# A change to a kernel

A Trainium2 kernel in raw Bass. Each change is traced through the code before it is run; then its result is given, and at the end why.

## The inputs

From the reference program:

~~~python
kernel_name = 'mk_dlrm_tower_d1_rec_r8_072e66'
~~~

The reference program's inputs, by name, type and shape:

~~~text
dense_ctx: float32 [1024, 16]
ids: int32 [1024, 32]
tbl_0: float32 [125000, 16]
tbl_1: float32 [12500, 16]
tbl_2: float32 [1250, 16]
tbl_3: float32 [1000, 16]
tbl_4: float32 [1250, 16]
tbl_5: float32 [125000, 16]
tbl_6: float32 [12500, 16]
tbl_7: float32 [1250, 16]
tbl_8: float32 [1250, 16]
tbl_9: float32 [1000, 16]
tbl_10: float32 [1250, 16]
tbl_11: float32 [12500, 16]
tbl_12: float32 [125000, 16]
tbl_13: float32 [1250, 16]
tbl_14: float32 [12500, 16]
tbl_15: float32 [12500, 16]
tbl_16: float32 [12500, 16]
tbl_17: float32 [1000, 16]
tbl_18: float32 [1250, 16]
tbl_19: float32 [1250, 16]
tbl_20: float32 [1000, 16]
tbl_21: float32 [1000, 16]
tbl_22: float32 [1250, 16]
tbl_23: float32 [1000, 16]
tbl_24: float32 [12500, 16]
tbl_25: float32 [125000, 16]
tbl_26: float32 [1000, 16]
tbl_27: float32 [12500, 16]
tbl_28: float32 [1000, 16]
tbl_29: float32 [1000, 16]
tbl_30: float32 [1000, 16]
tbl_31: float32 [12500, 16]
W_top1: float32 [208, 512]
b_top1: float32 [512]
W_top2: float32 [512, 256]
b_top2: float32 [256]
W_top3: float32 [256, 1]
L0_rec_W0: float32 [32, 32, 64]
L0_rec_W1: float32 [32, 64, 64]
L0_rec_W2: float32 [32, 64, 64]
~~~

## The kernel

This version passes the check below. Parts that the changes do not touch are left out, as marked.

~~~python
from contextlib import ExitStack
import concourse.bass as bass
from concourse import mybir
F32 = mybir.dt.float32
I32 = mybir.dt.int32
ALU = mybir.AluOpType
ACT = mybir.ActivationFunctionType
# ... lines 8 to 14 stand in the diff
NAT, SWP = 0, 1
def cin_tower(nc, dense_t, ids, tables, w0, w1, w2, wt1, bt1, wt2, bt2, wt3, out):
    DENSE, B = dense_t.shape
    M, H, K = w0.shape
    D = tables[0].shape[1]
    TILES = B // P
    HALVES = 2
    ND = D // HALVES
    N = ND * P
    NH = N // 2
    ROW = D * P
    CH = M // 4
    PAIRS = CH // 2
    CH0 = (M // 2) * M // P
    PAIRS0 = CH0 // 2
    EXTRA = P // (M // 2)
    NE = N // EXTRA
    F1 = wt1.shape[1]
# ... lines 33 to 38 stand in the diff
    def pool_pairs(b):
        return (3,) if b == 0 else (0, 1, 2)
    def l1_phases(b):
        return (NAT, SWP) if b == 0 else (SWP, NAT)
    def l1_dve(b):
        return [(v, j) for v in l1_phases(b) for j in range(PAIRS) if not (v == NAT and j in pool_pairs(b))]
    def l2_dve():
        return [(v, j) for v in (NAT, SWP) for j in range(PAIRS)]
    def l1_order(b):
        if b == 0:
            return [(NAT, 0), (NAT, 1), (NAT, 2), (SWP, 0), (SWP, 1), (SWP, 2), (NAT, 3), (SWP, 3)]
        return [(NAT, 0), (NAT, 1), (SWP, 0), (NAT, 2), (SWP, 1), (SWP, 2), (SWP, 3), (NAT, 3)]
    z_before = {}
    count = 0
    for i in range(PAIRS0):
        z_before[0, 0, i] = count
# ... lines 55 to 66 left out
    zp_before = {}
# ... lines 68 to 72 left out
    def l1_phase_end(b, v):
        return max(z_before[1, b, w, j] for w, j in l1_dve(b) if w == v) + 1
    def l0_end(b):
        return z_before[0, b, PAIRS0 - 1] + 1
    def l2_phase_end(b, v):
# ... lines 78 to 89 stand in the diff
        def ps(name, shape):
            return ctx.enter_context(nc.psum_tensor(name, shape, F32))
        def sem(name):
            return ctx.enter_context(nc.semaphore(name))
        x0t = nc.dram_tensor("x0t", [TILES * 2 * M, ROW], F32, kind="Internal")
        w0h = nc.dram_tensor("w0h", [M * 2 * H, K], F32, kind="Internal")
        w0m = nc.dram_tensor("w0m", [2 * M * H, K], F32, kind="Internal")
        x0b = [sb(f"x0b_{s}", [P, CH, N]) for s in range(HALVES)]
        x0_rep = sb("x0_rep", [P, N])
        x0_rot = sb("x0_rot", [P, CH0, N])
        x0_lo = sb("x0_lo", [P, NE])
        x0_hi = sb("x0_hi", [P, NE])
        z_dve = sb("z_dve", [P, Z_SLOTS, 2, N])
# ... lines 103 to 109 stand in the diff
        w_symb = z_pool[:, 0, 0, 0:CH0 * K].rearrange("p (c k) -> p c k", k=K)
        diag_scale = sb("diag_scale", [P, 1])
        extra_mask = sb("extra_mask", [P, EXTRA])
        w_ex = sb("w_ex", [P, K])
        w_exb = sb("w_exb", [P, K])
# ... lines 115 to 117 left out
        wt1_in = [z_pool[0:wt1_rows[i], 1, i, 0:F1] for i in range(2)]
        wt2_in = z_pool[:, 2, 0, 0:JC1 * F2].rearrange("p (c j) -> p c j", j=F2)
        wt1_s = [sb(f"wt1_{i}", [wt1_rows[i], JC1, P]) for i in range(2)]
        wt2_s = sb("wt2_s", [P, JC1, JC2, P])
        wt3_s = sb("wt3_s", [P, JC2])
# ... lines 123 to 129 stand in the diff
        h2 = sb("h2", [P, JC2, P])
        y_row = sb("y_row", [1, P])
        acc = [ps(f"acc{i}", [P, NH]) for i in range(3)]
        xq = [ps(f"xq{i}", [P, N]) for i in range(2)]
        psm = ps("psm", [P, 512])
        ids_in = sem("ids_in")
        dense_in = sem("dense_in")
# ... lines 137 to 142 left out
        x0b_in = [[sem(f"x0b_in_{s}_{half}") for half in range(2)] for s in range(HALVES)]
        rep_in = sem("rep_in")
        rot_in = [sem(f"rot_in_{i}") for i in range(PAIRS0)]
        ext_in = sem("ext_in")
        x0t0_written = [sem(f"x0t0_written_{g}") for g in range(GRP)]
        x0t_written = sem("x0t_written")
        out_written = sem("out_written")
# ... lines 150 to 156 stand in the diff
        mask_ready = sem("mask_ready")
        w_summed = sem("w_summed")
        w_ready = sem("w_ready")
        z_made = sem("z_made")
        z_used = sem("z_used")
        zp_made = sem("zp_made")
        zp_used = sem("zp_used")
        ze_made = sem("ze_made")
        ze_used = sem("ze_used")
        x1_ready = [sem("x1_nat_ready"), sem("x1_swp_ready")]
        x2_ready = [sem("x2_nat_ready"), sem("x2_swp_ready")]
        rep_ready = sem("rep_ready")
        xs_ready = sem("xs_ready")
        zacc_set = [sem(f"zacc{l}_set") for l in range(3)]
        zacc_added = [sem(f"zacc{l}_added") for l in range(3)]
        z_summed = sem("z_summed")
        zsum_ready = sem("zsum_ready")
        h1_done = sem("h1_done")
        h1_relu = sem("h1_relu")
        h2_done = sem("h2_done")
# ... lines 177 to 236 stand in the diff
                    for r in range(4):
                        sp.dma_start(w_cin[l][Q * r:Q * r + Q, v, :, :],
                                     bass.AP(w.tensor, r * K * K + (r + v) % 2 * Q * K,
                                             [[K, Q], [4 * K * K, CH], [1, K]])).then_inc(w_in, 16)
            load_dense(0)
# ... lines 242 to 283 stand in the diff
                nc.gpsimd.tensor_tensor(z_pool[:, k % ZP_SLOTS, :, :], x0b[b % 2][:, 2 * j:2 * j + 2, :],
                                        xs[:, :].unsqueeze(1).broadcast_to([P, 2, N]), ALU.mult).then_inc(zp_made, 1)
            def extra(b):
                pool.wait_ge(ext_in, 32 * (b + 1))
                if b > 0:
                    pool.wait_ge(ze_used, b)
                nc.gpsimd.tensor_tensor(z_extra[:, :], x0_lo[:, :], x0_hi[:, :], ALU.mult).then_inc(ze_made, 1)
# ... lines 291 to 299 left out
            gather_later(GATHER_FIRST - 6, GATHER_FIRST)
            pool.wait_ge(w_summed, 2)
            pool.wait_ge(mlp_ordered, 3)
            for b in range(BLOCKS):
# ... lines 304 to 343 stand in the diff
            nc.vector.tensor_reduce(extra_mask[:, :], ident[:, :].rearrange("p (m e) -> p e m", e=EXTRA),
                                    AXIS_X, ALU.add).then_inc(mask_ready, 1)
            nc.vector.tensor_tensor(sel[:, :], ident[:, 0:K], ident[:, K:2 * K], ALU.add).then_inc(mask_ready, 1)
            dve.wait_ge(mask_ready, 3)
            nc.vector.tensor_scalar(diag_scale[:, :], diag_scale[:, :], -0.5, 1.0, ALU.mult, ALU.add).then_inc(mask_ready, 1)
            dve.wait_ge(w0_in, (3 + CH0) * 16)
            nc.vector.tensor_tensor(w_ex[:, :], w_ex[:, :], w_exb[:, :], ALU.add).then_inc(w_summed, 1)
            nc.vector.tensor_tensor(w_sym[:, :, :], w_sym[:, :, :], w_symb[:, :, :], ALU.add).then_inc(w_summed, 1)
            dve.wait_ge(w_summed, 2)
            dve.wait_ge(mask_ready, 4)
            nc.vector.tensor_scalar(w_sym[:, 0, :], w_sym[:, 0, :], diag_scale[:, 0:1], None, ALU.mult).then_inc(w_ready, 1)
            nc.vector.tensor_tensor(w_extra[:, :, :], w_ex[:, :].unsqueeze(1).broadcast_to([P, EXTRA, K]),
# ... lines 356 to 377 stand in the diff
                for half in range(2):
                    for side in range(2):
                        ins = nc.scalar.activation(out_tile[K * half:K * half + K, NH * side:NH * side + NH],
                                                   acc[l][K * side:K * side + K, :], ACT.Relu)
                ins.then_inc(ready, 1)
            def spread_swp(out_tile, l, ready):
                for r in range(4):
                    for side in range(2):
                        row = K * side + (r + 1) % 2 * Q
# ... lines 387 to 429 stand in the diff
                                          [[P, P], [P * P, g1 - g0], [1, P]]),
                                  emb_t[:, g0:g1, :]).then_inc(written, 16)
            def move_first_tile(g0, g1):
                for g in range(g0, g1):
                    act.wait_ge(emb_transposed, g + 1)
                    ins = nc.scalar.copy(emb_t[:, g, :], psm[:, P * g:P * g + P])
# ... lines 436 to 451 stand in the diff
                nc.scalar.copy(zsum[1][0:K, :], psm[0:K, P:2 * P]).then_inc(zsum_ready, 1)
            def h1_out(t):
                act.wait_ge(h1_done, t + 1)
                for jc in range(JC1):
                    nc.scalar.activation(h1[:, jc, :], psm[:, P * jc:P * jc + P], ACT.Relu,
                                         bias=bt1_s[:, jc:jc + 1]).then_inc(h1_relu, 1)
            def h2_out(t):
                act.wait_ge(h2_done, t + 1)
                for jc in range(JC2):
                    ins = nc.scalar.activation(h2[:, jc, :], psm[:, P * jc:P * jc + P], ACT.Relu,
                                               bias=bt2_s[:, jc:jc + 1])
# ... lines 463 to 473 stand in the diff
                act.dma_start(bass.AP(w0m, rep0 * M * H * K, [[H * K, M], [1, H * K]]),
                              w0.rearrange("m h k -> m (h k)")).then_inc(w0_copied, 16)
            act.wait_ge(w0_copied, 64)
            act.dma_start(w_ex[:, :], bass.AP(w0h, (M // 2) * K,
                                              [[(2 * H + 1) * K, M // 2], [0, EXTRA], [1, K]])).then_inc(w0_in, 16)
            act.dma_start(w_exb[:, :], bass.AP(w0m, (M // 2) * H * K,
                                               [[(H + 1) * K, M // 2], [0, EXTRA], [1, K]])).then_inc(w0_in, 16)
            act.dma_start(w_sym[:, :, :],
                          bass.AP(w0h, 0, [[(2 * H + 1) * K, M], [CH0 * K, 4], [1, CH0 * K]])).then_inc(w0_in, 16)
# ... lines 483 to 493 left out
            for i in range(2):
                nc.scalar.copy(wt1_s[i][:, :, :],
                               wt1_in[i].rearrange("p (f c) -> p c f", c=JC1)).then_inc(mlp_ordered, 1)
# ... lines 497 to 555 stand in the diff
                        ins = nc.tensor.matmul(acc[l][K * side:K * side + K, :], weights[c],
# ... lines 557 to 618 stand in the diff
                                               start=i == 0, stop=i == 1)
# ... lines 620 to 626 stand in the diff
                                               h1[:, c, :], start=c == 0, stop=c == JC1 - 1)
# ... lines 628 to 634 stand in the diff
                ins.then_inc(y_done, 1)
            def keep_warm(n):
# ... lines 637 to 674 stand in the diff
            mlp3(TILES - 1)
N_TABLES = 32
def kernel(**inputs):
# ... lines 678 to 683 left out
    def dram(name, transposed=False):
        a = _np.ascontiguousarray(_np.asarray(inputs[name]).T if transposed else inputs[name])
        arrays[f"in_{name}_dram"] = a
        return nc.dram_tensor(f"in_{name}_dram", a.shape, _mybir.dt.from_np(a.dtype), kind="ExternalInput").ap()
    tables = [dram(f"tbl_{f}") for f in range(N_TABLES)]
# ... lines 689 to 693 left out
~~~

## The check

Each version is built for the chip and then run in the instruction-level simulator with its race detector on. The run must end, and the outputs must be finite and agree with the reference within bounds. A version can fail by a data race, a semaphore race, a deadlock, NaN or inf, wrong values, a read of memory that it has not written, or a refusal by the build. The simulator fills memory that was never written with NaN and refuses most reads of bytes that still belong to an earlier tile. The race detector takes semaphore waits and drains, with what follows from them, as order. Queue order serves between TensorE's matmuls and transposes, except in the row-tile case below; on another engine it does not order a compute instruction's write after an earlier compute instruction's read, whatever the distance. It also counts as data races, when nothing orders them, two engines on one PSUM bank and 32-partition quadrant, reads included; two matmuls from different row tiles of one tiling mode into one bank and quadrant; and two Pool instructions in which different Q7 cores both read or both write the same 16 partitions, the cores being counted from each operand's start partition. A wait on an engine's compute instruction covers its earlier compute instructions. Most reads of SBUF or PSUM bytes last written under another tensor's name are refused, padding included.

## Change 1, to the kernel above

~~~diff
--- before.py
+++ after.py
@@ -8,7 +8,7 @@
 AXIS_X = mybir.AxisListType.X
 P = 128
 Q = 32
-GATHER_FIRST, GATHER_BLOCK = 22, 20
+GATHER_FIRST, GATHER_SECOND, GATHER_BLOCK = 22, 26, 16
 Z_SLOTS = 5
 ZP_SLOTS = 3
 WARM_L0, WARM_FIRST_X = 7, 5
@@ -33,6 +33,7 @@
     F2 = wt2.shape[1]
     JC1, JC2 = F1 // P, F2 // P
     GRP = M * D // P
+    HG, HM, HALF = GRP // 2, M // 2, GRP // 2 * P
     BLOCKS = TILES * HALVES
     LAST = BLOCKS - 1
     assert M == 32 and K == 64 and HALVES == 2
@@ -78,12 +79,15 @@
         return z_before[2, b, v, PAIRS - 1] + 1
     def zp_end(b):
         return zp_before[b, pool_pairs(b)[-1]] + 1
-    ps_steps = [("T", 0)]
-    for b in range(BLOCKS):
-        t = b // 2
-        names = [("Z", t - 1), ("T", t + 1), ("M1", t - 1)] if b % 2 == 0 else [("M2", t - 1), ("M3", t - 1)]
-        ps_steps += [(name, tile) for name, tile in names if 0 <= tile < TILES]
-    ps_steps += [(name, TILES - 1) for name in ("Z", "M1", "M2", "M3")]
+    PER_TILE = z_before[2, 5, NAT, 0] - z_before[2, 3, NAT, 0]
+    ZP_PER_TILE = zp_before[4, 0] - zp_before[2, 0]
+    assert PER_TILE % Z_SLOTS == 0 and ZP_PER_TILE % ZP_SLOTS == 0
+    def blk(t, k):
+        return 2 * t + k if isinstance(t, int) else 2 + k
+    def since(t, per_tile):
+        return 0 if isinstance(t, int) else per_tile * (t - 1)
+    def is_last(t, k):
+        return isinstance(t, int) and 2 * t + k == LAST
     with ExitStack() as ctx:
         def sb(name, shape, dt=F32):
             return ctx.enter_context(nc.sbuf_tensor(name, shape, dt))
@@ -103,7 +107,8 @@
         z_pool = sb("z_pool", [P, ZP_SLOTS, 2, N])
         z_extra = sb("z_extra", [P, NE])
         xs = sb("xs", [P, N])
-        zacc = [[sb(f"zacc{l}_{i}", [P, NH]) for i in range(2)] for l in range(3)]
+        zrelu = [sb(f"zrelu{l}", [P, NH]) for l in range(3)]
+        zacc = [sb(f"zacc{l}", [P, NH]) for l in range(3)]
         zsum = [sb("zsum01", [2 * K, P]), sb("zsum2_dense", [K + DENSE, P])]
         sel = sb("sel", [P, K])
         w_sym = sb("w_sym", [P, CH0, K])
@@ -123,7 +128,7 @@
         bt1_s = sb("bt1_s", [P, JC1])
         bt2_s = sb("bt2_s", [P, JC2])
         ids_all = sb("ids_all", [P, TILES, M], I32)
-        emb = [sb(f"emb{i}", [P, M * D]) for i in range(2)]
+        emb = sb("emb", [P, M * D])
         emb_t = sb("emb_t", [P, GRP, P])
         ident = sb("ident", [P, P])
         h1 = sb("h1", [P, JC1, P])
@@ -150,7 +155,7 @@
         ident_zeroed = sem("ident_zeroed")
         ident_ready = sem("ident_ready")
         gathered0 = [sem(f"gathered0_{g}") for g in range(GRP)]
-        gathered = [sem(f"gathered_{i}") for i in range(2)]
+        gathered = [sem(f"gathered_half{i}") for i in range(2)]
         emb_transposed = sem("emb_transposed")
         emb0_copied = sem("emb0_copied")
         emb_copied = sem("emb_copied")
@@ -177,60 +182,71 @@
         h2_relu = sem("h2_relu")
         y_done = sem("y_done")
         y_copied = sem("y_copied")
-        def x0b_ready(b, j):
-            s, half = b % 2, j // 2
+        def x0b_ready(t, s, j):
             first = 2 * 4 * 16 if s == 0 else 4 * 16
-            return x0b_in[s][half], first + 4 * 16 * (b // 2)
-        def bank(phase):
-            return xq[phase % 2]
-        def acc_done(l, b):
+            return x0b_in[s][j // 2], 4 * 16 * t + first
+        def bank(k, i):
+            return xq[(k + i) % 2]
+        def l1_made(t, k, v):
+            return z_made, l1_phase_end(blk(t, k), v) + since(t, PER_TILE)
+        def l0_made(t, k):
+            return z_made, l0_end(blk(t, k)) + since(t, PER_TILE)
+        def l2_made(t, k, v):
+            return z_made, l2_phase_end(blk(t, k), v) + since(t, PER_TILE)
+        def pool_made(t, k):
+            return zp_made, zp_end(blk(t, k)) + since(t, ZP_PER_TILE)
+        def acc_done(l, t, k):
             if l == 0:
-                return ze_used, b + 1
+                return ze_used, 2 * t + k + 1
+            b = blk(t, k)
             if l == 1:
                 v, j = l1_order(b)[-1]
-                return z_used, z_before[1, b, v, j] + 1
-            return z_used, l2_phase_end(b, SWP)
-        def ps_step_read(i):
-            name, t = ps_steps[i]
-            if name == "T":
-                return (emb0_copied, GRP) if t == 0 else (emb_copied, t)
-            if name == "Z":
-                return zsum_ready, t + 1
-            if name == "M1":
-                return h1_relu, JC1 * (t + 1)
-            if name == "M2":
-                return h2_relu, t + 1
-            return y_copied, t + 1
+                return z_used, z_before[1, b, v, j] + 1 + since(t, PER_TILE)
+            return z_used, l2_phase_end(b, SWP) + since(t, PER_TILE)
         block = ctx.enter_context(nc.Block())
         @block.sync
         def _(sp):
-            def x0_rows(b, row, dims, col=0):
-                t, s = b // 2, b % 2
-                return bass.AP(x0t, t * (2 * M * ROW) + (row * ROW + s * N + col), dims)
-            def load_x0b(b, c0, c1):
+            def x0_rows(t, s, row, dims):
+                return bass.AP(x0t, t * (2 * M * ROW) + (row * ROW + s * N), dims)
+            def load_x0b(t, s, c0, c1):
                 for r in range(4):
-                    sp.dma_start(x0b[b % 2][Q * r:Q * r + Q, c0:c1, :],
-                                 x0_rows(b, r + 4 * c0, [[0, Q], [4 * ROW, c1 - c0], [1, N]])
-                                 ).then_inc(x0b_in[b % 2][c0 // (CH // 2)], 16)
-            def load_l0(b):
-                sp.dma_start(x0_rep[:, :], x0_rows(b, 0, [[ROW, M], [0, 4], [1, N]])).then_inc(rep_in, 16)
+                    sp.dma_start(x0b[s][Q * r:Q * r + Q, c0:c1, :],
+                                 x0_rows(t, s, r + 4 * c0, [[0, Q], [4 * ROW, c1 - c0], [1, N]])
+                                 ).then_inc(x0b_in[s][c0 // (CH // 2)], 16)
+            def load_l0(t, s):
+                sp.dma_start(x0_rep[:, :], x0_rows(t, s, 0, [[ROW, M], [0, 4], [1, N]])).then_inc(rep_in, 16)
                 for c in range(CH0):
-                    sp.dma_start(x0_rot[:, c, :], x0_rows(b, c, [[ROW, M], [CH0 * ROW, 4], [1, N]])
+                    sp.dma_start(x0_rot[:, c, :], x0_rows(t, s, c, [[ROW, M], [CH0 * ROW, 4], [1, N]])
                                  ).then_inc(rot_in[c // 2], 16)
                 sp.dma_start(x0_lo[:, :],
-                             x0_rows(b, 0, [[ROW, M // 2], [NE, EXTRA], [1, NE]])).then_inc(ext_in, 16)
+                             x0_rows(t, s, 0, [[ROW, M // 2], [NE, EXTRA], [1, NE]])).then_inc(ext_in, 16)
                 sp.dma_start(x0_hi[:, :],
-                             x0_rows(b, M // 2, [[ROW, M // 2], [NE, EXTRA], [1, NE]])).then_inc(ext_in, 16)
-            def wait_x0t(t):
-                if t == 0:
-                    for g in range(GRP):
-                        sp.wait_ge(x0t0_written[g], 32)
-                else:
-                    sp.wait_ge(x0t_written, 32 * t)
+                             x0_rows(t, s, M // 2, [[ROW, M // 2], [NE, EXTRA], [1, NE]])).then_inc(ext_in, 16)
             def load_dense(t):
-                if t > 0:
+                sp.dma_start(zsum[1][K:K + DENSE, :],
+                             bass.AP(dense_t.tensor, t * P, [[B, DENSE], [1, P]])).then_inc(dense_in, 16)
+            def body(t):
+                first_tile, last_tile = isinstance(t, int) and t == 0, isinstance(t, int) and t == TILES - 1
+                for k in range(2):
+                    if not is_last(t, k):
+                        if not (first_tile and k == 0):
+                            sp.wait_ge(*l2_made(t, k - 1, SWP))
+                            sp.wait_ge(*pool_made(t, k - 1))
+                        for half in range(2):
+                            load_x0b(t + k, 1 - k, CH // 2 * half, CH // 2 * (half + 1))
+                    if first_tile and k == 0:
+                        sp.wait_ge(*l0_made(0, 0))
+                        sp.wait_ge(ze_made, 1)
+                        load_l0(0, 1)
+                    if not last_tile:
+                        if k == 0:
+                            sp.wait_ge(x0t_written, 64 * (t + 1))
+                        sp.wait_ge(*l0_made(t, k + 1))
+                        sp.wait_ge(ze_made, 2 * t + k + 2)
+                        load_l0(t + 1, k)
+                if not first_tile:
                     sp.wait_ge(h1_done, t)
-                sp.dma_start(zsum[1][K:K + DENSE, :], bass.AP(dense_t.tensor, t * P, [[B, DENSE], [1, P]])).then_inc(dense_in, 16)
+                    load_dense(t)
             sp.dma_start(ids_all[:, :, :], ids.rearrange("(t p) f -> p t f", p=P)).then_inc(ids_in, 16)
             for l, (w, w_in) in enumerate(((w1, w1_in), (w2, w2_in))):
                 for v in (NAT, SWP):
@@ -242,42 +258,26 @@
             for g in range(GRP):
                 sp.wait_ge(x0t0_written[g], 32)
                 if g == GRP - 1:
-                    load_l0(0)
-                load_x0b(0, 2 * g, 2 * g + 2)
-            for b in range(BLOCKS):
-                if b < LAST:
-                    wait_x0t((b + 1) // 2)
-                    if b > 0:
-                        sp.wait_ge(z_made, l2_phase_end(b - 1, SWP))
-                        sp.wait_ge(zp_made, zp_end(b - 1))
-                    load_x0b(b + 1, 0, CH // 2)
-                    load_x0b(b + 1, CH // 2, CH)
-                if b == 0:
-                    sp.wait_ge(z_made, l0_end(0))
-                    sp.wait_ge(ze_made, 1)
-                    load_l0(1)
-                if b < LAST - 1:
-                    wait_x0t((b + 2) // 2)
-                    sp.wait_ge(z_made, l0_end(b + 1))
-                    sp.wait_ge(ze_made, b + 2)
-                    load_l0(b + 2)
-                if b % 2 == 1 and b > 1:
-                    load_dense(b // 2)
+                    load_l0(0, 0)
+                load_x0b(0, 0, 2 * g, 2 * g + 2)
+            body(0)
+            for t in range(1, TILES):
+                body(t)
             sp.wait_ge(out_written, 16 * TILES)
         @block.gpsimd
         def _(pool):
             def gather(t, f, done):
                 nc.gpsimd.indirect_dma_start(
-                    out=emb[t % 2][:, D * f:D * f + D], out_offset=None, in_=tables[f],
+                    out=emb[:, D * f:D * f + D], out_offset=None, in_=tables[f],
                     in_offset=bass.IndirectOffsetOnAxis(ap=ids_all[:, t, f:f + 1], axis=0)).then_inc(done, 16)
             def gather_later(i0, i1):
                 for i in range(i0, min(i1, (TILES - 1) * M)):
                     t, f = 1 + i // M, i % M
-                    if f == 0 and t > 1:
-                        pool.wait_ge(emb_transposed, GRP * (t - 1))
-                    gather(t, f, gathered[t % 2])
+                    if f % HM == 0:
+                        pool.wait_ge(emb_transposed, GRP * (t - 1) + HG * (f // HM + 1))
+                    gather(t, f, gathered[f // HM])
             def multiply(b, j):
-                pool.wait_ge(*x0b_ready(b, j))
+                pool.wait_ge(*x0b_ready(b // 2, b % 2, j))
                 k = zp_before[b, j]
                 if k >= ZP_SLOTS:
                     pool.wait_ge(zp_used, k + 1 - ZP_SLOTS)
@@ -304,40 +304,60 @@
                 pool.wait_ge(xs_ready, b + 1)
                 for j in pool_pairs(b):
                     multiply(b, j)
-                g = GATHER_FIRST + GATHER_BLOCK * b
-                gather_later(g, g + GATHER_BLOCK // 2)
+                n = GATHER_SECOND if b == 0 else GATHER_BLOCK
+                g = GATHER_FIRST if b == 0 else GATHER_FIRST + GATHER_SECOND + GATHER_BLOCK * (b - 1)
+                gather_later(g, g + n // 2)
                 if b < LAST:
                     extra(b + 1)
-                gather_later(g + GATHER_BLOCK // 2, g + GATHER_BLOCK)
+                gather_later(g + n // 2, g + n)
         @block.vector
         def _(dve):
-            def product(k, in0, in1):
-                if k >= Z_SLOTS:
-                    dve.wait_ge(z_used, k + 1 - Z_SLOTS)
-                nc.vector.tensor_tensor(z_dve[:, k % Z_SLOTS, :, :], in0.unsqueeze(1).broadcast_to([P, 2, N]), in1,
+            def product(base, t, in0, in1):
+                if not isinstance(t, int) or base >= Z_SLOTS:
+                    dve.wait_ge(z_used, base + 1 - Z_SLOTS + since(t, PER_TILE))
+                nc.vector.tensor_tensor(z_dve[:, base % Z_SLOTS, :, :], in0.unsqueeze(1).broadcast_to([P, 2, N]), in1,
                                         ALU.mult).then_inc(z_made, 1)
-            def cin_pair(l, b, v, j, phase):
-                dve.wait_ge(*x0b_ready(b, j))
-                dve.wait_ge((x1_ready if l == 1 else x2_ready)[v], b + 1)
-                product(z_before[l, b, v, j], bank(phase)[:, :], x0b[b % 2][:, 2 * j:2 * j + 2, :])
-            def layer0(b, in0):
+            def cin_pair(l, t, k, v, j, i):
+                dve.wait_ge(*x0b_ready(t, k, j))
+                dve.wait_ge((x1_ready if l == 1 else x2_ready)[v], 2 * t + k + 1)
+                product(z_before[l, blk(t, k), v, j], t, bank(k, i)[:, :], x0b[k][:, 2 * j:2 * j + 2, :])
+            def layer0(t, k, in0):
                 for i in range(PAIRS0):
-                    dve.wait_ge(rot_in[i], 32 * (b + 1))
-                    product(z_before[0, b, i], in0, x0_rot[:, 2 * i:2 * i + 2, :])
-            def add_relu(l, b):
-                t = b // 2
-                dve.wait_ge(*acc_done(l, b))
+                    dve.wait_ge(rot_in[i], 32 * (2 * t + k + 1))
+                    product(z_before[0, blk(t, k), i], t, in0, x0_rot[:, 2 * i:2 * i + 2, :])
+            def add_relu(l, t):
+                dve.wait_ge(*acc_done(l, t, 1))
                 dve.wait_ge(zacc_set[l], t + 1)
                 if l == 0:
-                    dve.wait_ge(xs_ready, b + 1)
-                    dve.wait_ge(x1_ready[NAT], b + 1)
-                    dve.wait_ge(x1_ready[SWP], b + 1)
+                    dve.wait_ge(xs_ready, 2 * t + 2)
+                    dve.wait_ge(x1_ready[NAT], 2 * t + 2)
+                    dve.wait_ge(x1_ready[SWP], 2 * t + 2)
+                    if not (isinstance(t, int) and t == 0):
+                        dve.wait_ge(z_summed, t)
                 if l == 1:
-                    dve.wait_ge(x2_ready[NAT], b + 1)
-                    dve.wait_ge(x2_ready[SWP], b + 1)
-                z = zacc[l][t % 2]
-                nc.vector.scalar_tensor_tensor(z[:, :], acc[l][:, :], 0.0, z[:, :], ALU.max,
+                    dve.wait_ge(x2_ready[NAT], 2 * t + 2)
+                    dve.wait_ge(x2_ready[SWP], 2 * t + 2)
+                nc.vector.scalar_tensor_tensor(zacc[l][:, :], acc[l][:, :], 0.0, zrelu[l][:, :], ALU.max,
                                                ALU.add).then_inc(zacc_added[l], 1)
+            def body(t):
+                first_tile = isinstance(t, int) and t == 0
+                for k in range(2):
+                    for i, (v, j) in enumerate(l1_dve(blk(t, k))):
+                        cin_pair(1, t, k, v, j, l1_phases(blk(t, k)).index(v))
+                        if k == 0 and i == 1 and first_tile is False:
+                            dve.wait_ge(z_used, l2_phase_end(blk(t, -1), SWP) + since(t, PER_TILE))
+                            dve.wait_ge(zacc_set[2], t)
+                            nc.vector.scalar_tensor_tensor(zacc[2][:, :], acc[2][:, :], 0.0, zrelu[2][:, :], ALU.max,
+                                                           ALU.add).then_inc(zacc_added[2], 1)
+                        if k == 1 and i == 4:
+                            add_relu(0, t)
+                    if not is_last(t, k):
+                        dve.wait_ge(rep_ready, 2 * t + k + 1)
+                        layer0(t, k + 1, bank(k, 2)[:, :])
+                    for i, (v, j) in enumerate(l2_dve()):
+                        cin_pair(2, t, k, v, j, 3 + v)
+                        if k == 1 and i == 4:
+                            add_relu(1, t)
             dve.wait_ge(ident_ready, 1)
             nc.vector.tensor_reduce(diag_scale[:, :], ident[:, :].rearrange("p (m q) -> p m q", q=4)[:, :, 0],
                                     AXIS_X, ALU.add).then_inc(mask_ready, 1)
@@ -356,22 +376,13 @@
                                     extra_mask[:, :].unsqueeze(2).broadcast_to([P, EXTRA, K]),
                                     ALU.mult).then_inc(w_ready, 1)
             dve.wait_ge(rep_in, 16)
-            layer0(0, x0_rep[:, :])
-            for b in range(BLOCKS):
-                for i, (v, j) in enumerate(l1_dve(b)):
-                    cin_pair(1, b, v, j, 5 * b + l1_phases(b).index(v))
-                    if b > 0 and b % 2 == 0 and i == 1:
-                        add_relu(2, b - 1)
-                    if b % 2 == 1 and i == 4:
-                        add_relu(0, b)
-                if b < LAST:
-                    dve.wait_ge(rep_ready, b + 1)
-                    layer0(b + 1, bank(5 * b + 2)[:, :])
-                for i, (v, j) in enumerate(l2_dve()):
-                    cin_pair(2, b, v, j, 5 * b + 3 + v)
-                    if b % 2 == 1 and i == 4:
-                        add_relu(1, b)
-            add_relu(2, LAST)
+            layer0(0, 0, x0_rep[:, :])
+            body(0)
+            with dve.Fori(1, TILES - 2) as t:
+                body(t)
+            body(TILES - 2)
+            body(TILES - 1)
+            add_relu(2, TILES - 1)
         @block.scalar
         def _(act):
             def spread_nat(out_tile, l, ready):
@@ -387,43 +398,40 @@
                         ins = nc.scalar.activation(out_tile[Q * r:Q * r + Q, NH * side:NH * side + NH],
                                                    acc[l][row:row + Q, :], ACT.Relu)
                 ins.then_inc(ready, 1)
-            def x1_nat(b):
-                act.wait_ge(*acc_done(0, b))
-                if b > 0:
-                    act.wait_ge(z_made, l2_phase_end(b - 1, SWP))
-                spread_nat(bank(5 * b + l1_phases(b).index(NAT)), 0, x1_ready[NAT])
-            def x1_swp(b):
-                act.wait_ge(*acc_done(0, b))
-                if b > 0:
-                    act.wait_ge(z_made, l2_phase_end(b - 1, NAT))
-                spread_swp(bank(5 * b + l1_phases(b).index(SWP)), 0, x1_ready[SWP])
-            def x1_pool(b):
-                act.wait_ge(*acc_done(0, b))
-                if b > 0:
-                    act.wait_ge(zp_made, zp_end(b - 1))
+            def x1_nat(t, k):
+                act.wait_ge(*acc_done(0, t, k))
+                if blk(t, k) > 0:
+                    act.wait_ge(*l2_made(t, k - 1, SWP))
+                spread_nat(bank(k, l1_phases(blk(t, k)).index(NAT)), 0, x1_ready[NAT])
+            def x1_swp(t, k):
+                act.wait_ge(*acc_done(0, t, k))
+                if blk(t, k) > 0:
+                    act.wait_ge(*l2_made(t, k - 1, NAT))
+                spread_swp(bank(k, l1_phases(blk(t, k)).index(SWP)), 0, x1_ready[SWP])
+            def x1_pool(t, k):
+                act.wait_ge(*acc_done(0, t, k))
+                if blk(t, k) > 0:
+                    act.wait_ge(*pool_made(t, k - 1))
                 spread_nat(xs, 0, xs_ready)
-            def x2_nat(b):
-                act.wait_ge(*acc_done(1, b))
-                act.wait_ge(z_made, l1_phase_end(b, l1_phases(b)[1]))
-                spread_nat(bank(5 * b + 3), 1, x2_ready[NAT])
-            def x2_swp(b):
-                act.wait_ge(*acc_done(1, b))
-                if b < LAST:
-                    act.wait_ge(z_made, l0_end(b + 1))
-                spread_swp(bank(5 * b + 4), 1, x2_ready[SWP])
-            def rep(b):
-                act.wait_ge(rep_in, 16 * (b + 1))
-                act.wait_ge(z_made, l1_phase_end(b - 1, l1_phases(b - 1)[0]))
+            def x2_nat(t, k):
+                act.wait_ge(*acc_done(1, t, k))
+                act.wait_ge(*l1_made(t, k, l1_phases(blk(t, k))[1]))
+                spread_nat(bank(k, 3), 1, x2_ready[NAT])
+            def x2_swp(t, k):
+                act.wait_ge(*acc_done(1, t, k))
+                if not is_last(t, k):
+                    act.wait_ge(*l0_made(t, k + 1))
+                spread_swp(bank(k, 4), 1, x2_ready[SWP])
+            def rep(t, k):
+                act.wait_ge(rep_in, 16 * (2 * t + k + 1))
+                act.wait_ge(*l1_made(t, k - 1, l1_phases(blk(t, k - 1))[0]))
                 for side in range(2):
-                    ins = nc.scalar.copy(bank(5 * (b - 1) + 2)[:, NH * side:NH * side + NH],
+                    ins = nc.scalar.copy(bank(k - 1, 2)[:, NH * side:NH * side + NH],
                                          x0_rep[:, NH * side:NH * side + NH])
                 ins.then_inc(rep_ready, 1)
-            def set_relu(l, b):
-                t = b // 2
-                act.wait_ge(*acc_done(l, b))
-                if t > 1:
-                    act.wait_ge(z_summed, t - 1)
-                nc.scalar.activation(zacc[l][t % 2][:, :], acc[l][:, :], ACT.Relu).then_inc(zacc_set[l], 1)
+            def set_relu(l, t, k):
+                act.wait_ge(*acc_done(l, t, k))
+                nc.scalar.activation(zrelu[l][:, :], acc[l][:, :], ACT.Relu).then_inc(zacc_set[l], 1)
             def write_x0t(t, g0, g1, written):
                 for rep_ in range(2):
                     act.dma_start(bass.AP(x0t, t * (2 * M * ROW) + (rep_ * M * ROW + g0 * P * P),
@@ -436,16 +444,18 @@
                     ins.then_inc(emb0_copied, 1)
                     act.wait_ge(emb0_copied, g + 1)
                     write_x0t(0, g, g + 1, x0t0_written[g])
-            def move_tile(t):
-                if t == 1:
-                    for g in range(GRP):
-                        act.wait_ge(x0t0_written[g], 32)
-                else:
-                    act.wait_ge(x0t_written, 32 * (t - 1))
-                act.wait_ge(emb_transposed, GRP * (t + 1))
-                nc.scalar.copy(emb_t[:, :, :], psm[:, :].rearrange("p (g b) -> p g b", g=GRP)).then_inc(emb_copied, 1)
-                act.wait_ge(emb_copied, t)
-                write_x0t(t, 0, GRP, x0t_written)
+            def move_half(t, h):
+                if h == 0:
+                    if isinstance(t, int) and t == 1:
+                        for g in range(GRP):
+                            act.wait_ge(x0t0_written[g], 32)
+                    else:
+                        act.wait_ge(x0t_written, 64 * (t - 1))
+                act.wait_ge(emb_transposed, GRP * t + HG * (h + 1))
+                nc.scalar.copy(emb_t[:, HG * h:HG * h + HG, :],
+                               psm[:, HALF:2 * HALF].rearrange("p (g b) -> p g b", g=HG)).then_inc(emb_copied, 1)
+                act.wait_ge(emb_copied, 2 * (t - 1) + h + 1)
+                write_x0t(t, HG * h, HG * h + HG, x0t_written)
             def zsum_out(t):
                 act.wait_ge(z_summed, t + 1)
                 nc.scalar.copy(zsum[0][:, :], psm[:, 0:P])
@@ -463,11 +473,48 @@
                 ins.then_inc(h2_relu, 1)
             def y_out(t):
                 act.wait_ge(y_done, t + 1)
-                if t > 0:
+                if not (isinstance(t, int) and t == 0):
                     act.wait_ge(out_written, 16 * t)
                 nc.scalar.copy(y_row[0:1, :], psm[0:1, 0:P]).then_inc(y_copied, 1)
                 act.wait_ge(y_copied, t + 1)
                 act.dma_start(bass.AP(out.tensor, t * P, [[P, 1], [1, P]]), y_row[0:1, :]).then_inc(out_written, 16)
+            def body(t):
+                first_tile, last_tile = isinstance(t, int) and t == 0, isinstance(t, int) and t == TILES - 1
+                more = not isinstance(t, int) or t + 2 < TILES
+                for k in range(2):
+                    last = is_last(t, k)
+                    if k == 0 and first_tile:
+                        move_half(1, 0)
+                    elif k == 0 and not last_tile:
+                        move_half(t + 1, 1)
+                    x2_nat(t, k)
+                    x2_swp(t, k)
+                    if not last:
+                        x1_pool(t, k + 1)
+                    if k == 0:
+                        if not first_tile:
+                            zsum_out(t - 1)
+                        set_relu(1, t, 0)
+                    elif not first_tile:
+                        h2_out(t - 1)
+                    if not last:
+                        x1_swp(t, k + 1)
+                        if k == 1:
+                            set_relu(0, t, 2)
+                    if k == 0 and first_tile:
+                        move_half(1, 1)
+                    if k == 1 and more:
+                        move_half(t + 2, 0)
+                    if k == 1 and not first_tile:
+                        y_out(t - 1)
+                    if not last:
+                        x1_nat(t, k + 1)
+                    if k == 0:
+                        set_relu(2, t, 0)
+                        if not first_tile:
+                            h1_out(t - 1)
+                    if not last_tile:
+                        rep(t, k + 2)
             for rep0 in range(2):
                 act.dma_start(bass.AP(w0h, rep0 * H * K, [[2 * H * K, M], [1, H * K]]),
                               w0.rearrange("m h k -> m (h k)")).then_inc(w0_copied, 16)
@@ -497,59 +544,36 @@
             nc.scalar.copy(wt2_s[:, :, :, :],
                            wt2_in.rearrange("p c (f j) -> p c j f", j=JC2)).then_inc(mlp_ordered, 1)
             move_first_tile(1, GRP)
-            x1_nat(0)
-            x1_swp(0)
-            x1_pool(0)
-            set_relu(0, 0)
-            rep(1)
-            for b in range(BLOCKS):
-                t, even = b // 2, b % 2 == 0
-                x2_nat(b)
-                x2_swp(b)
-                if b < LAST:
-                    x1_pool(b + 1)
-                if even:
-                    if t > 0:
-                        zsum_out(t - 1)
-                    set_relu(1, b)
-                    if t < TILES - 1:
-                        move_tile(t + 1)
-                elif t > 0:
-                    h2_out(t - 1)
-                if b < LAST:
-                    x1_swp(b + 1)
-                    if not even:
-                        set_relu(0, b + 1)
-                if not even and t > 0:
-                    y_out(t - 1)
-                if b < LAST:
-                    x1_nat(b + 1)
-                if even:
-                    set_relu(2, b)
-                    if t > 0:
-                        h1_out(t - 1)
-                if b < LAST - 1:
-                    rep(b + 2)
+            x1_nat(0, 0)
+            x1_swp(0, 0)
+            x1_pool(0, 0)
+            set_relu(0, 0, 0)
+            rep(0, 1)
+            body(0)
+            with act.Fori(1, TILES - 2) as t:
+                body(t)
+            body(TILES - 2)
+            body(TILES - 1)
             zsum_out(TILES - 1)
             h1_out(TILES - 1)
             h2_out(TILES - 1)
             y_out(TILES - 1)
         @block.tensor
         def _(pe):
-            def claim(l, b):
-                if b == 0:
+            def claim(l, t, k):
+                if blk(t, k) == 0:
                     return
                 if l == 0:
-                    pe.wait_ge(xs_ready, b)
-                    pe.wait_ge(x1_ready[NAT], b)
-                    pe.wait_ge(x1_ready[SWP], b)
+                    pe.wait_ge(xs_ready, 2 * t + k)
+                    pe.wait_ge(x1_ready[NAT], 2 * t + k)
+                    pe.wait_ge(x1_ready[SWP], 2 * t + k)
                 if l == 1:
-                    pe.wait_ge(x2_ready[NAT], b)
-                    pe.wait_ge(x2_ready[SWP], b)
-                if (b - 1) % 2 == 0:
-                    pe.wait_ge(zacc_set[l], (b - 1) // 2 + 1)
+                    pe.wait_ge(x2_ready[NAT], 2 * t + k)
+                    pe.wait_ge(x2_ready[SWP], 2 * t + k)
+                if k == 1:
+                    pe.wait_ge(zacc_set[l], t + 1)
                 else:
-                    pe.wait_ge(zacc_added[l], (b - 1) // 2 + 1)
+                    pe.wait_ge(zacc_added[l], t + k // 2)
             def pair(l, z, weights, start, stop):
                 for c in range(2):
                     for side in range(2):
@@ -557,62 +581,63 @@
                                                z[:, c, NH * side:NH * side + NH],
                                                start=start and c == 0, stop=stop and c == 1)
                 return ins
-            def layer0(b):
-                claim(0, b)
+            def layer0(t, k):
+                claim(0, t, k)
                 for i in range(PAIRS0):
-                    k = z_before[0, b, i]
-                    pe.wait_ge(z_made, k + 1)
-                    pair(0, z_dve[:, k % Z_SLOTS, :, :], [w_sym[:, 2 * i + c, :] for c in range(2)],
+                    n = z_before[0, blk(t, k), i]
+                    pe.wait_ge(z_made, n + 1 + since(t, PER_TILE))
+                    pair(0, z_dve[:, n % Z_SLOTS, :, :], [w_sym[:, 2 * i + c, :] for c in range(2)],
                          i == 0, False).then_inc(z_used, 1)
-                pe.wait_ge(ze_made, b + 1)
+                pe.wait_ge(ze_made, 2 * t + k + 1)
                 for e in range(EXTRA // 2):
                     for side in range(2):
                         ins = nc.tensor.matmul(acc[0][K * side:K * side + K, NE * e:NE * e + NE],
                                                w_extra[:, EXTRA // 2 * side + e, :], z_extra[:, :],
                                                start=False, stop=e == EXTRA // 2 - 1)
                 ins.then_inc(ze_used, 1)
-            def cin_pair(l, b, v, j, i):
+            def cin_pair(l, t, k, v, j, i):
                 weights = [w_cin[l - 1][:, v, 2 * j + c, :] for c in range(2)]
+                b = blk(t, k)
                 if l == 1 and v == NAT and j in pool_pairs(b):
-                    k = zp_before[b, j]
-                    pe.wait_ge(zp_made, k + 1)
-                    pair(l, z_pool[:, k % ZP_SLOTS, :, :], weights, i == 0, i == 2 * PAIRS - 1).then_inc(zp_used, 1)
+                    n = zp_before[b, j]
+                    pe.wait_ge(zp_made, n + 1 + since(t, ZP_PER_TILE))
+                    pair(l, z_pool[:, n % ZP_SLOTS, :, :], weights, i == 0, i == 2 * PAIRS - 1).then_inc(zp_used, 1)
                 else:
-                    k = z_before[l, b, v, j]
-                    pe.wait_ge(z_made, k + 1)
-                    pair(l, z_dve[:, k % Z_SLOTS, :, :], weights, i == 0, i == 2 * PAIRS - 1).then_inc(z_used, 1)
-            def claim_ps(name, t):
-                pe.wait_ge(*ps_step_read(ps_steps.index((name, t)) - 1))
+                    n = z_before[l, b, v, j]
+                    pe.wait_ge(z_made, n + 1 + since(t, PER_TILE))
+                    pair(l, z_dve[:, n % Z_SLOTS, :, :], weights, i == 0, i == 2 * PAIRS - 1).then_inc(z_used, 1)
             def transpose_first():
                 for g in range(GRP):
                     pe.wait_ge(gathered0[g], 16 * M // GRP)
                     if g > 0:
                         pe.wait_ge(emb0_copied, g)
-                    nc.tensor.transpose(psm[:, P * g:P * g + P], emb[0][:, P * g:P * g + P],
+                    nc.tensor.transpose(psm[:, P * g:P * g + P], emb[:, P * g:P * g + P],
                                         ident[:, :]).then_inc(emb_transposed, 1)
-            def transpose_tile(t):
-                pe.wait_ge(gathered[t % 2], 16 * M * ((t + 1) // 2))
-                claim_ps("T", t)
-                for g in range(GRP):
-                    nc.tensor.transpose(psm[:, P * g:P * g + P], emb[t % 2][:, P * g:P * g + P],
+            def transpose_half(t, h):
+                pe.wait_ge(gathered[h], 16 * HM * t)
+                if isinstance(t, int) and t == 1 and h == 0:
+                    pe.wait_ge(emb0_copied, GRP)
+                else:
+                    pe.wait_ge(emb_copied, 2 * (t - 1) + h)
+                for g in range(HG):
+                    c = P * (HG * h + g)
+                    nc.tensor.transpose(psm[:, HALF + P * g:HALF + P * g + P], emb[:, c:c + P],
                                         ident[:, :]).then_inc(emb_transposed, 1)
             def sum_d(t):
                 for l in range(3):
                     pe.wait_ge(zacc_added[l], t + 1)
-                claim_ps("Z", t)
                 last = ND // 2 - 1
                 for d in range(ND // 2):
                     for l in range(2):
-                        nc.tensor.matmul(psm[K * l:K * l + K, 0:P], sel[:, :], zacc[l][t % 2][:, P * d:P * d + P],
+                        nc.tensor.matmul(psm[K * l:K * l + K, 0:P], sel[:, :], zacc[l][:, P * d:P * d + P],
                                          start=d == 0, stop=d == last)
                 for d in range(ND // 2):
-                    ins = nc.tensor.matmul(psm[0:K, P:2 * P], sel[:, :], zacc[2][t % 2][:, P * d:P * d + P],
+                    ins = nc.tensor.matmul(psm[0:K, P:2 * P], sel[:, :], zacc[2][:, P * d:P * d + P],
                                            start=d == 0, stop=d == last)
                 ins.then_inc(z_summed, 1)
             def mlp1(t):
                 pe.wait_ge(zsum_ready, t + 1)
                 pe.wait_ge(dense_in, 16 * (t + 1))
-                claim_ps("M1", t)
                 for jc in range(JC1):
                     for i in range(2):
                         ins = nc.tensor.matmul(psm[:, P * jc:P * jc + P], wt1_s[i][:, jc, :], zsum[i][:, :],
@@ -620,7 +645,6 @@
                 ins.then_inc(h1_done, 1)
             def mlp2(t):
                 pe.wait_ge(h1_relu, JC1 * (t + 1))
-                claim_ps("M2", t)
                 for jc in range(JC2):
                     for c in range(JC1):
                         ins = nc.tensor.matmul(psm[:, P * jc:P * jc + P], wt2_s[:, c, jc, :],
@@ -628,7 +652,6 @@
                 ins.then_inc(h2_done, 1)
             def mlp3(t):
                 pe.wait_ge(h2_relu, t + 1)
-                claim_ps("M3", t)
                 for c in range(JC2):
                     ins = nc.tensor.matmul(psm[0:1, 0:P], wt3_s[:, c:c + 1], h2[:, c, :],
                                            start=c == 0, stop=c == JC2 - 1)
@@ -637,38 +660,58 @@
                 for _i in range(n):
                     nc.tensor.matmul(psm[:, :], ident[:, :], emb_t[:, :, :].rearrange("p g b -> p (g b)"),
                                      start=True, stop=True)
+            def body(t):
+                first_tile, last_tile = isinstance(t, int) and t == 0, isinstance(t, int) and t == TILES - 1
+                more = not isinstance(t, int) or t + 2 < TILES
+                for k in range(2):
+                    claim(1, t, k)
+                    for i, (v, j) in enumerate(l1_order(blk(t, k))):
+                        cin_pair(1, t, k, v, j, i)
+                        if k == 0 and i == 2:
+                            if first_tile:
+                                transpose_half(1, 0)
+                            elif not last_tile:
+                                transpose_half(t + 1, 1)
+                    if not is_last(t, k):
+                        layer0(t, k + 1)
+                    if not first_tile:
+                        if k == 0:
+                            sum_d(t - 1)
+                        else:
+                            mlp2(t - 1)
+                    claim(2, t, k)
+                    for i, (v, j) in enumerate(l2_dve()):
+                        cin_pair(2, t, k, v, j, i)
+                        if i == 2 and k == 0 and first_tile:
+                            transpose_half(1, 1)
+                        if i == 2 and k == 1 and more:
+                            transpose_half(t + 2, 0)
+                        if i == 4 and k == 1 and not first_tile:
+                            mlp3(t - 1)
+                    if not first_tile:
+                        if k == 0:
+                            if not last_tile:
+                                pe.wait_ge(emb_copied, 2 * (t + 1))
+                            mlp1(t - 1)
+                        else:
+                            pe.wait_ge(y_copied, t)
             pe.wait_ge(ident_ready, 1)
             transpose_first()
             pe.wait_ge(emb0_copied, GRP)
             pe.wait_ge(x0t0_written[GRP - 1], 32)
             keep_warm(WARM_L0)
             pe.wait_ge(w_ready, 2)
-            layer0(0)
+            layer0(0, 0)
             keep_warm(WARM_FIRST_X)
             pe.wait_ge(w1_in, 8 * 16)
             pe.wait_ge(w2_in, 8 * 16)
             pe.wait_ge(mlp_in, 6 * 16)
             pe.wait_ge(mlp_ordered, 3)
-            for b in range(BLOCKS):
-                t, even = b // 2, b % 2 == 0
-                claim(1, b)
-                for i, (v, j) in enumerate(l1_order(b)):
-                    cin_pair(1, b, v, j, i)
-                if b < LAST:
-                    layer0(b + 1)
-                if even and t > 0:
-                    sum_d(t - 1)
-                if not even and t > 0:
-                    mlp2(t - 1)
-                claim(2, b)
-                for i, (v, j) in enumerate(l2_dve()):
-                    cin_pair(2, b, v, j, i)
-                    if even and i == 1 and t < TILES - 1:
-                        transpose_tile(t + 1)
-                    if not even and i == 4 and t > 0:
-                        mlp3(t - 1)
-                if even and t > 0:
-                    mlp1(t - 1)
+            body(0)
+            with pe.Fori(1, TILES - 2) as t:
+                body(t)
+            body(TILES - 2)
+            body(TILES - 1)
             sum_d(TILES - 1)
             mlp1(TILES - 1)
             mlp2(TILES - 1)
~~~

### Trace

1. Hunks in order.
 - Constants: GATHER_SECOND=26, GATHER_BLOCK 20→16. HG, HM and HALF added.
 - `ps_steps` removed; PER_TILE, ZP_PER_TILE, `blk`, `since`, `is_last` added.
 - `zacc[l][2]` becomes one `zacc[l]` plus `zrelu[l]`; `emb` goes from two buffers to one; `gathered` is now per half.
 - Helpers take (t, k); `ps_step_read` goes.
 - SP: loads regrouped in `body(t)`, unrolled in Python.
 - Pool: gathers wait per half on `emb_transposed`.
 - DVE: `Fori` for middle tiles; `add_relu` reads `zrelu`, writes `zacc`.
 - ACT: `move_tile` becomes `move_half`; `Fori`.
 - PE: `claim_ps` removed everywhere; `transpose_tile` becomes `transpose_half` into psm columns HALF..2*HALF; two bare waits added in `body`; `Fori`.

2. Sizes. M=32, K=64. `psm` is [P,512] fp32, which is 2 KiB, one bank. `emb_t[:, :, :].rearrange(...)` into `psm[:, :]` gives GRP*P=512, so GRP=4, D=16, ND=8, N=1024, NH=512, CH=8, PAIRS=4, CH0=4, PAIRS0=2. HG=2, HM=16, HALF=256. Halves land in psm columns 256..511.

3. Do slots stay right in the loops? A block b>0 makes 2 layer-0, 5 layer-1 and 8 layer-2 products, 15 in all, so PER_TILE=30, a multiple of 5. Pool makes 6 a tile, a multiple of 3. With a register t, `blk` gives block 2+k and `since` adds 30*(t-1), so slot and threshold agree with the unrolled numbering. `bank(k, i)` has parity k+i, and the old 5*b+i has parity b+i = k+i. This holds.

4. Gather supply. Before block 0, 22 gathers of tile 1 are issued; after block 0, 48; after block b, 48+16b. `transpose_half(t+1, 1)` in block 2t needs 32(t+1), and after block 2t-1 there are 32t+32. `transpose_half(t+2, 0)` in block 2t+1 needs 32t+48, and after block 2t there are 48+32t. In block 0, half (1,1) needs 32, reached in the first 13 gathers (35). Index 32 (tile 2, f=0) waits `emb_transposed` ≥ 4+2=6, met by half (1,0) at layer-1 i==2 of block 0, which needs only 16 gathers. No cycle appears. Some of the Pool preamble is left out, so its interplay with the new tile-1 wait is not judged.

5. Counts on shared DMA semaphores. `gathered[h]` at 16*16*t: gathers of tile t+1 wait for transposition of that half of t, so no later increment fills the count. `x0t_written`: four DMAs a tile, 64. `move_half(t, 0)` waits 64*(t-1), all earlier ones landed, before new increments. SP's 64*(t+1) can only be met by all of tile t+1. It closes. `emb_t` is protected by the same wait.

6. `zrelu` and `zacc` reuse. ACT overwrites `zrelu[l]` for tile t+1 after `acc_done(l, ...)`, which needs the PE `claim`, which waits `zacc_added[l]` ≥ t+1. For k=2, `t + k // 2` = t+1, right. DVE overwrites `zacc[0]` after `z_summed` ≥ t; zacc[1] and zacc[2] come later on DVE behind that wait. `sum_d(t-1)` comes in PE block 2t, and the DVE wait in block 2t+1, so no deadlock. This closes.

7. SP loads. `load_x0b(t + k, 1 - k, ...)`: k=1 loads tile t+1 half 0, after `x0t_written` 64*(t+1) at k=0. Thresholds 128+64t and 64+64t match the loads. Closed.

8. `psm` without `claim_ps`. PE writes per tile t≥1: `transpose_half(t+1,1)` (block 2t, layer 1, i==2), `sum_d(t-1)` after `layer0(t,1)`, `mlp1(t-1)`, `mlp2(t-1)`, `transpose_half(t+2,0)`, `mlp3(t-1)`. ACT reads: move_half(t+1,1), zsum_out, h1_out, h2_out, move_half(t+2,0), y_out. Is each read over before the next PE write to the bank?

9. First pair at t=1: ACT's `move_half(2, 1)` reads `psm[:, HALF:2 * HALF]` on all four quadrants and raises `emb_copied` to 4. PE then runs `sum_d(0)`, writing `psm[K * l:K * l + K, 0:P]`, all four quadrants of the same bank. `sum_d` waits only `zacc_added[l]` ≥ 1. The wait `pe.wait_ge(emb_copied, 2 * (t + 1))`, 4 here, stands later, before `mlp1`.

10. Could another wait imply emb_copied 4? Between `transpose_half(2,1)` and `sum_d(0)`, PE waits for the rest of layer 1 of block 2 and for `layer0(1, 1)`. Block 2's x1 tiles and xs come from ACT's body(0). `claim(0,1,1)` wants xs_ready and x1_ready 3 and zacc_set[0] 2, all from body(0). The DVE layer-0 product wants rep_ready 3, from `rep(0, 3)` at the end of body(0), and rot_in for block 3, loaded by SP under tile 1's x0t. `zacc_added[2]` needs zacc_set[2] 1, body(0). ACT's `move_half(2, 1)` is the first thing in body(1), after all these. `transpose_half(2,1)` itself waits emb_copied 3, only half 0. So nothing orders this read before `sum_d(0)`.

11. Do disjoint columns save it? The Trainium skill's PSUM page says TensorE writing while another engine reads one bank × quadrant collides even at disjoint columns, and must be guarded by bank. The check counts it as a data race.

12. Other pairs. `transpose_half(t+2, 0)` waits emb_copied 2(t+1) but no h2_relu; ACT's `h2_out(t-1)` comes after x2_swp and x1_pool, so it may still be reading psm while PE is at layer-2 i==2. `mlp3(t-1)` waits only h2_relu t, while `move_half(t+2, 0)` may be reading. Both are the same fault. mlp1→h1_out→mlp2 closes on `h1_relu`, zsum_out→mlp1 on `zsum_ready`, and y_out→next transposes on `pe.wait_ge(y_copied, t)`.

13. Weighing. Counters, slots and gathers hold, and no deadlock shows. The bank sharing between transposed halves and the MLP steps lacks order, first at `sum_d(0)` against `move_half(2, 1)`; it exists in every tile from 1 that has a successor. The missing order depends on no timing. Forecast: a data race on the PSUM bank of `psm`.

Verdict before the run: it fails with a data race (chance of passing: 6 in 100).

### Result

The version failed with a data race.

~~~text
PsumBankConflict: PSUM bank conflict (core 0): PE WRITE(psm) and the earlier Activation READ(psm) both use PSUM bank 7, partitions 0-31, and nothing orders them: the earlier instruction is Activation instruction #124 and engine PE is only synchronized with Activation instructions through #123.
Prior Instruction I-2223 : ACT TensorCopy wait:S[emb_transposed]>=R[Activation_tmp_2220] out=[dt.float32@emb_t_set+256:[[512, 128], [1, 256]]] in=[dt.float32@psm_set+256:[[512, 128], [1, 256]]]  update:S[emb_copied]++1
Current Instruction I-3007 :  PE Matmult wait:S[zacc2_added]>=R[PE_PE___fori_2893_i_snap_2896] out=[dt.float32@psm_set:[[512, 64], [1, 128]]] in=[dt.float32@zacc0_set:[[512, 128], [1, 128]], dt.float32@sel_set:[[64, 128], [1, 64]]] start_tensor_calc=True stop_tensor_calc=False tile_size=(128, 64) tile_position=(0, 0) 
~~~

## Trying a fix

Steps 9 and 12 found it: "Activation instruction #124" is `move_half(2, 1)`'s copy from column 256; PE I-3007 is `sum_d(0)`'s first matmul, waiting only on `zacc_added`. The `emb_copied` wait belongs before `sum_d`; `transpose_half(t + 2, 0)` needs `h2_relu`, and `mlp3` needs `emb_copied` 2t+3.

~~~diff
--- before.py
+++ after.py
@@ -677,4 +677,6 @@
                     if not first_tile:
                         if k == 0:
+                            if not last_tile:
+                                pe.wait_ge(emb_copied, 2 * (t + 1))
                             sum_d(t - 1)
                         else:
@@ -686,11 +688,13 @@
                             transpose_half(1, 1)
                         if i == 2 and k == 1 and more:
+                            if not first_tile:
+                                pe.wait_ge(h2_relu, t)
                             transpose_half(t + 2, 0)
                         if i == 4 and k == 1 and not first_tile:
+                            if more:
+                                pe.wait_ge(emb_copied, 2 * t + 3)
                             mlp3(t - 1)
                     if not first_tile:
                         if k == 0:
-                            if not last_tile:
-                                pe.wait_ge(emb_copied, 2 * (t + 1))
                             mlp1(t - 1)
                         else:
~~~

Every PE write to `psm` then follows the last ACT read of it. The new risk is deadlock. `move_half(t + 1, 1)` needs only work before `sum_d`; `h2_out(t - 1)` needs `mlp2` and earlier work; `move_half(t + 2, 0)` follows `x1_swp(t, 2)`, which needs the four NAT products, already consumed when PE stands at i == 4. All three waits can be met. A second fault in the loops or left-out lines could still surface. Chance of passing: 87 in 100.

The patched version passed the check.

With the three waits the run ends and no race is reported; the one before `sum_d` orders the reported pair. The patched version was not run on a chip. It cures the fault: each wait counts an increment of the ACT instruction that reads `psm`. It gives up the overlap of those reads with `sum_d`, `transpose_half(t + 2, 0)` and `mlp3`. The two waits for step 12's pairs were not tested alone. The printed code shows no further place to mend.

## Why change 1 failed

The deciding rule is in the check and on the Trainium skill's PSUM page: two engines may not use one bank and quadrant at once, disjoint columns included.

Before the change, `claim_ps` made each step in `ps_steps` after tile 0's transposes wait for the ACT read of the step before it. The change removed that chain and moved the transposes to other places among the users of the bank.

On a chip. An overlap of the two is what that page reports as `PSUM_COLLISION`, with wrong read data. No chip run is shown.

The trace in hindsight. Steps 9 to 11 decided it and hold: they name the unordered pair, find no indirect order, and rule out disjoint columns as protection. 

Step 12 named two further pairs, and the patched version adds a wait for each. Whether either would have been reported alone was not run. Step 4 left Pool's preamble unjudged because part of it is left out; the patched version passed without a change to it.

To carry over. When a chain of waits that serialises all users of one PSUM bank is removed and the users are reordered, pair each access with the last earlier access by another engine to the same bank and quadrant, disjoint columns included, and find the wait, or the chain of waits through other engines, that orders the two.
